# A change to a kernel

A Trainium2 kernel in raw Bass. Each change is traced through the code before it is run; then its result is given, and at the end why.

## The inputs

From the reference program:

~~~python
kernel_name = 'mk_adaln_d1_jaxref_r4_df1b01'
~~~

The reference program's inputs, by name, type and shape:

~~~text
L0_attn_x: float32 [4, 2048, 512]
L0_attn_Wqkv: float32 [1536, 512]
L0_attn_bqkv: float32 [1536]
L0_attn_Wo: float32 [512, 512]
L0_attn_bo: float32 [512]
L0_ffn_gate_weight: float32 [128, 512]
L0_ffn_gate_up_proj: float32 [48, 384, 512]
L0_ffn_down_proj: float32 [48, 512, 192]
L0_ffn_old_to_new: int32 [128]
L0_c: float32 [4, 512]
L0_wmod: float32 [512, 3072]
~~~

## The kernel

This version passes the check below. Parts that the changes do not touch are left out, as marked.

~~~python
from contextlib import ExitStack
import numpy as np
import concourse.bass as bass
from concourse import mybir
F32 = mybir.dt.float32
F32R = mybir.dt.float32r
BF16 = mybir.dt.bfloat16
I32 = mybir.dt.int32
ALU = mybir.AluOpType
ACT = mybir.ActivationFunctionType
AX = mybir.AxisListType
P = 128
NB, T, C, H, HD = 4, 2048, 512, 16, 32
KT = C // P
CH = 512
NCH = T // CH
TPC = CH // P
NT = T // P
GH = P // HD
NG = H // GH
NTOK = NB * T
NOLD, NEW, TOPK = 128, 48, 8
# ... lines 23 to 27 left out
SCALE = float(HD) ** -0.5
# ... lines 29 to 32 left out
K_ID, K_NEG, K_U, K_ONE = 0, 128, 640, 768
# ... lines 34 to 40 stand in the diff
    p = np.arange(P)
# ... lines 42 to 45 left out
    k[:, K_I48:K_I48 + NEW] = np.arange(NEW)
# ... lines 47 to 51 left out
    k[:, K_T4:K_T4 + TPC] = np.arange(TPC)
# ... lines 53 to 58 stand in the diff
    theta = np.power(np.float32(10000.0), (-np.power(np.float32(2.0), d) / np.float32(HD)).astype(np.float32)).astype(np.float32)
    pos = np.arange(1, T + 1, dtype=np.float32)
# ... lines 61 to 63 left out
    return (np.tile(np.concatenate([cos, cos]), (GH, 1)),
            np.tile(np.concatenate([-sin, sin]), (GH, 1)))
def plan():
    tiles = [(qb, c, min(CH, (qb + 1) * P - c * CH)) for qb in range(NT) for c in range(qb // TPC + 1)]
    units = []
    for j in range(NCH):
        units += [(j, kb, 0, False) for kb in range(0, TPC * j, 2)]
        units += [(j, TPC * j, 0, True), (j, TPC * j + 2, 2 * P, True)]
# ... lines 72 to 100 stand in the diff
    def begin(self, n):
        self.base, self.k = n * self.per, 0
    def link(self, ins, passed=None):
# ... lines 104 to 106 left out
        if passed is not None:
            self.eng.sem_inc(passed, 1)
    def end(self):
        assert self.k == self.per, self.k
def adaln_block(nc, x, wqkv, bqk, bv, wo, bo, cT, wmod, gwT, o2n_col, o2n_row, wgu, wdn, cos, sin, kst, out):
    with ExitStack() as ctx:
        sems = []
        def sem(name, bumped=True):
            s = ctx.enter_context(nc.semaphore(name))
            if bumped:
                sems.append(s)
            return s
# ... lines 119 to 122 left out
        otd = dram("otd", [NB, NG, P, T])
        table = dram("table", [NROW, ROW])
        idxd = dram("idxd", [2, NEW * 256], I32)
        at = [0]
        def place(name, shape, dt):
            size = int(np.prod(shape[1:])) * (2 if dt == BF16 else 4)
            t = nc.alloc_sbuf_tensor_at(name, shape, dt, offset=BASE + at[0])
            at[0] += (size + 63) // 64 * 64
            return t
        BASE = (nc.sbuf_base + 63) // 64 * 64
        K = place("consts", [P, NK], F32)
        hT = place("hT", [P, KT, T], F32)
# ... lines 135 to 156 left out
        at[0] = PHASE
        cs = place("cs", [P, 2, T], F32)
        W = place("W", [P, KT, 3 * P], F32)
        bqg = place("bqg", [P, 2], F32)
        bvg = place("bvg", [P, P], F32)
# ... lines 162 to 175 stand in the diff
        at[0] = PHASE
# ... lines 177 to 181 left out
        at[0] = PHASE
# ... lines 183 to 210 left out
        at[0] = PHASE
# ... lines 212 to 226 left out
        PS = ctx.enter_context(nc.psum_tensor("PS", [P, 8, 512], F32))
        S1 = [PS[:, 0], PS[:, 1]]
        S2 = [PS[:, 2:4], PS[:, 4:6]]
        O = [PS[:, 6], PS[:, 7]]
# ... lines 231 to 252 left out
        varC_ready = sem("varC_ready")
# ... lines 254 to 263 stand in the diff
        q_hi = sem("q_hi")
        q_lo = sem("q_lo")
        qk_in = [sem("qk_in0"), sem("qk_in1")]
# ... lines 267 to 272 stand in the diff
        pv_done = sem("pv_done")
        o_rec = sem("o_rec")
        o_norm = sem("o_norm")
        den_inv = sem("den_inv")
        ot_ready = sem("ot_ready")
        ot_out = sem("ot_out")
# ... lines 279 to 316 left out
        d_ps = sem("d_ps")
        wv_ready = sem("wv_ready")
        z_ready = sem("z_ready")
        scat = sem("scat", False)
        ENGINES = 5
        LOADED = 6 * 16
        def wait_apart(eng, sem, value):
            eng.wait_ge(sem, value if sem in (scat, *xg_in) else ONE + value)
            eng.sem_inc(passed, 1)
        def meet(eng, n):
            eng.sem_inc(passed, 1)
# ... lines 328 to 331 left out
        def _(sp):
            for s in sems:
                sp.sem_inc(s, ONE)
# ... lines 335 to 345 left out
            with sp.Fori(0, NB) as b:
                meet(sp, 3 * b + 1)
                with sp.Fori(0, NCH // 2) as jj:
                    for u in range(2):
                        wait_apart(sp, xhat_ready, TPC * (NCH * b + 2 * jj))
                        sp.dma_start(xin[:, u], x[b, 2 * jj + u].rearrange("(t p) c -> p t c", p=P)).then_inc(x_in[u], 16)
# ... lines 352 to 380 stand in the diff
                for i, m in ((0, GA), (2, CB1), (3, SB)):
                    sp.dma_start(rows[:, i], modd[b, m * C:(m + 1) * C].partition_broadcast(P)).then_inc(rows_in, 16)
                with sp.Fori(0, NCH) as j:
# ... lines 384 to 386 left out
                    for g in range(NG):
                        sp.dma_start(otc[:, g], otd[b, g, :, bass.ds(j * CH, CH)]).then_inc(c_in, 16)
                    sp.dma_start(xc[:, :, :], x[b, j].rearrange("(t p) c -> p t c", p=P)).then_inc(c_in, 16)
                    wait_apart(sp, x1_ready, ci + 1)
                    sp.dma_start(out[bass.ds(ci * CH, CH), :].rearrange("(t p) c -> p t c", p=P), x1[:, :, :]).then_inc(c_out, 16)
                    wait_apart(sp, h2_ready, ci + 1)
                    sp.dma_start(table[bass.ds(ci * CH, CH), 0:C].rearrange("(t p) c -> p t c", p=P), h2[:, :, :]).then_inc(c_out, 16)
                    wait_apart(sp, n_sb, ci + 1)
                    sp.dma_start(table[bass.ds(ci * CH, CH), C:ROW].rearrange("(t p) c -> p t c", p=P), gN[:, :, :]).then_inc(g_out, 16)
# ... lines 396 to 398 left out
            wait_apart(sp, slots_sb, 1)
# ... lines 400 to 420 stand in the diff
            nc.gpsimd.memset(tot[:, :], 0.0)
            nc.gpsimd.memset(Racc[:, :, :], 0.0)
            with pool.Fori(0, NB) as b:
                meet(pool, 3 * b + 1)
                with pool.Fori(0, NCH) as j:
                    wait_apart(pool, var_ready, NCH * b + j + 1)
                    nc.gpsimd.tensor_tensor(rsA[:, :], rsA[:, :], K[:, K_MH:K_MH + TPC], ALU.pow).then_inc(rs_done, 1)
                meet(pool, 3 * b + 2)
                nc.gpsimd.memset(QK[3 * HD:3 * HD + 1, :, 1, :].bitcast(F32), 1.0).then_inc(ones_set, 1)
# ... lines 430 to 450 stand in the diff
                wait_apart(pool, gabo, b + 1)
                with pool.Fori(0, NCH) as j:
                    ci = NCH * b + j
                    pool.wait_ge(c_in, ONE + 80 * (ci + 1))
                    nc.gpsimd.tensor_tensor(xc[:, :, :], xc[:, :, :], rows[:, 1:2].broadcast_to([P, TPC, C]), ALU.add).then_inc(xg_ready, 1)
# ... lines 456 to 465 stand in the diff
                    pool.indirect_dma_start(GBr[:, u, f, :], None, gbd[:, :],
                                            bass.IndirectOffsetOnAxis(ap=it[:, u, 1, f:f + 1], axis=0)).then_inc(xg_in[u], 16)
            def scatter(ee, u, first=False):
                for f in range(2):
                    wait_apart(pool, z_ready, 4 * ee + 2 * u + f + 1)
                    if not (first and f == 0):
# ... lines 472 to 488 stand in the diff
        @block.scalar
        def _(act):
            act.wait_ge(consts_in, ONE + 96)
            nc.scalar.activation(ce[:, :, :], csT[:, :, :], ACT.Exp, scale=-1.0).then_inc(silu_e, 1)
            with act.Fori(0, NB) as b:
                meet(act, 3 * b + 1)
                with act.Fori(0, NCH) as j:
                    ci = NCH * b + j
                    act.wait_ge(hT_ps, ONE + ci + 1)
                    for ct in range(KT):
# ... lines 499 to 528 stand in the diff
                    for t in range(TPC):
                        act.wait_ge(t_ps, ONE + TPC * ci + t + 1)
                        nc.scalar.activation(h2T[:, :, t * P:(t + 1) * P], PS[:, 2].rearrange("p (c q) -> p c q", c=KT), ACT.Copy).then_inc(t_sb, 1)
# ... lines 532 to 534 left out
                    nc.scalar.activation(gT[:, :, :], PS[:, 2].rearrange("p (c q) -> p c q", c=TPC), ACT.Copy).then_inc(gt_sb, 1)
                    act.wait_ge(gt_ps, ONE + 2 * ci + 2)
                    nc.scalar.activation(mTb[:, :, :], PS[:, 2].rearrange("p (c q) -> p c q", c=TPC), ACT.Copy).then_inc(gt_sb, 1)
            meet(act, 3 * NB + 1)
            def xt_copy(n):
                for i in range(2):
                    act.wait_ge(xt_ps, ONE + 2 * n + i + 1)
                    act.wait_ge(gu_ps, ONE + 2 * n)
                    nc.scalar.activation(XT[:, i], PS[:, i, 0:2 * CAP].rearrange("p (k s) -> p k s", k=2), ACT.Copy).then_inc(xt_sb, 1)
# ... lines 544 to 553 left out
        def _(pe):
            mm = nc.tensor.matmul
            pe.wait_ge(cs_ready, ONE + 1)
            for m in range(6):
                for k in range(KT):
                    last = mm(PS[0:NB, m], csT[:, k, :], wm[:, k, m * C:(m + 1) * C], start=k == 0, stop=k == KT - 1)
                last.then_inc(mod_ps, 1)
            pe.wait_ge(mod_done, ONE + 1)
            for i in range(2 * KT):
# ... lines 563 to 569 stand in the diff
                    ci = NCH * b + j
                    pe.wait_ge(hT_sb, ONE + KT * ci)
                    for t in range(TPC):
                        pe.wait_ge(xhat_ready, ONE + TPC * ci + t + 1)
                        for ct in range(KT):
                            last = nc.tensor.transpose(PS[:, ct, t * P:(t + 1) * P], xhat[:, t, ct * P:(ct + 1) * P], ident)
# ... lines 576 to 612 stand in the diff
                            u = step[2]
                            j, kb, q0, diag = UNITS[u]
                            n = NU * h + u
                            if u == 0:
# ... lines 617 to 639 stand in the diff
                    ci = NCH * b + j
                    pe.wait_ge(c_in, ONE + 80 * (ci + 1))
                    for t in range(TPC):
                        pe.wait_ge(y_used, ONE + TPC * ci + max(t - 1, 0))
                        for k in range(KT):
                            last = mm(PS[:, t % 2], otc[:, k, t * P:(t + 1) * P], wot[:, k, :], start=k == 0, stop=k == KT - 1)
# ... lines 646 to 710 left out
            def down(n, u, ee):
                pe.wait_ge(h_ready, ONE + n + 1)
                for f in range(2):
                    pe.wait_ge(z_ready, ONE + 2 * n)
                    for q in range(2):
                        last = mm(PS[0:HALF, 4 + f, :], hb[:, q, f * HALF:(f + 1) * HALF], Wd[:, u, q, :], start=q == 0, stop=q == 1)
                    last.then_inc(d_ps, 1)
# ... lines 718 to 732 left out
        def _(dve):
# ... lines 734 to 740 left out
            v.tensor_tensor(csT[:, :, :], csT[:, :, :], ce[:, :, :], ALU.mult).then_inc(cs_ready, 1)
# ... lines 742 to 751 left out
            for m in range(6):
# ... lines 753 to 756 left out
                elif m in (GA, GB):
# ... lines 758 to 761 left out
                    if m == GB:
                        v.tensor_tensor(dst, dst, sgn[:, :], ALU.mult).then_inc(mod_done, 1)
                    else:
                        pre.link(v.tensor_tensor(dst, dst, sgn[:, :], ALU.mult))
# ... lines 766 to 768 left out
            pre.link(v.tensor_copy(modc[:, :, :].rearrange("p b k -> p k b"), PS[:, 6, 0:2 * KT * NB].rearrange("p (k b) -> p k b", b=NB)))
# ... lines 770 to 776 stand in the diff
                    for u in range(2):
# ... lines 778 to 786 left out
                        v.tensor_scalar(rsA[:, :], mvA[:, :, 1], EPS, None, ALU.add).then_inc(var_ready, 1)
                        dve.wait_ge(rs_done, ONE + ci + 1)
                        dve.wait_ge(hT_ps, ONE + ci)
                        for t in range(TPC):
                            last = v.tensor_scalar(xhat[:, t, :], xin[:, u, t, :], mvA[:, t, 0:1], rsA[:, t:t + 1], ALU.subtract, ALU.mult)
                            last.then_inc(xhat_ready, 1)
# ... lines 793 to 822 stand in the diff
                                                       accum_out=part[:, qb, cc:cc + 1]).then_inc(s1_free, 1)
                            else:
# ... lines 825 to 835 stand in the diff
                            nn = NCH * h + j
# ... lines 837 to 848 stand in the diff
                    ci = NCH * b + j
                    c.begin(ci)
                    dve.wait_ge(c_out, ONE + 32 * ci)
                    for t in range(TPC):
                        dve.wait_ge(y_ps, ONE + TPC * ci + t + 1)
                        v.tensor_tensor(x1[:, t, :], PS[:, t % 2], rows[:, 0], ALU.mult).then_inc(y_used, 1)
                    dve.wait_ge(y_used, ONE + TPC * (ci + 1))
                    dve.wait_ge(xg_ready, ONE + ci + 1)
                    v.tensor_tensor(x1[:, :, :], x1[:, :, :], xc[:, :, :], ALU.add).then_inc(x1_ready, 1)
# ... lines 858 to 864 left out
                    v.tensor_scalar(rsC[:, :], mvC[:, :, 1], EPS, None, ALU.add).then_inc(varC_ready, 1)
# ... lines 866 to 876 left out
                    v.tensor_tensor(key[:, :, :], key[:, :, :], lmx[:, :].unsqueeze(2).broadcast_to([P, TPC, NOLD]), ALU.subtract).then_inc(key_ready, 1)
# ... lines 878 to 890 left out
                    v.tensor_tensor(ex[:, :, :], ex[:, :, :], gs[:, :].unsqueeze(2).broadcast_to([P, TPC, NOLD]), ALU.mult).then_inc(g_ready, 1)
# ... lines 892 to 919 left out
                    v.tensor_tensor(Racc[:, :, :].rearrange("p (b g) c -> p b (g c)", g=2), Racc[:, :, :].rearrange("p (b g) c -> p b (g c)", g=2),
                                    PS[:, 5:8], ALU.add).then_inc(r_sb, 1)
# ... lines 922 to 933 left out
            d.link(v.tensor_tensor(emp[:, :, :], emp[:, :, :], K[:, K_DUM:K_DUM + 16].unsqueeze(1).broadcast_to([P, 6, 16]), ALU.mult))
            d.link(v.tensor_tensor(tok1[:, :, :], tok1[:, :, :], emp[:, :, :], ALU.add))
            d.link(v.tensor_scalar(sidx[:, 0], tok1[:, :, :], 1.0, None, ALU.subtract))
            d.link(v.tensor_scalar(sidx[:, 1], sidx[:, 0], 11, None, ALU.logical_shift_right))
# ... lines 938 to 944 stand in the diff
                    g2 = PS[0:HALF, 2, 0:2 * CAP].rearrange("p (k s) -> p k s", k=2)
                    u2 = PS[0:HALF, 3, 0:2 * CAP].rearrange("p (k s) -> p k s", k=2)
                    dve.wait_ge(e_ready, ONE + e + 1)
                    ch.link(v.tensor_scalar(e1[:, :, :], e1[:, :, :], 1.0, None, ALU.add))
                    ch.link(v.reciprocal(e1[:, :, :], e1[:, :, :]))
                    ch.link(v.tensor_tensor(e1[:, :, :], e1[:, :, :], g2, ALU.mult))
                    dve.wait_ge(gu_ps, ONE + 2 * e + 2)
                    dve.wait_ge(d_ps, ONE + 2 * e)
                    v.tensor_tensor(hb[:, :, :], e1[:, :, :], u2, ALU.mult).then_inc(h_ready, 1)
# ... lines 954 to 968 stand in the diff
    def rows_first(w, n):
        return w.reshape(-1, P, n).transpose(1, 0, 2)
    w3 = np.asarray(L0_attn_Wqkv).reshape(3, NG, P, KT, P)
    b3 = np.asarray(L0_attn_bqkv).reshape(3, NG, P)
# ... lines 973 to 1002 left out
~~~

## The check

Each version is built for the chip and then run in the instruction-level simulator with its race detector on. The run must end, and the outputs must be finite and agree with the reference within bounds. A version can fail by a data race, a semaphore race, a deadlock, NaN or inf, wrong values, a read of memory that it has not written, or a refusal by the build. The simulator fills memory that was never written with NaN and refuses most reads of bytes that still belong to an earlier tile.

## Change 1, to the kernel above

~~~diff
--- before.py
+++ after.py
@@ -34,7 +34,8 @@
 K_I48, K_A16, K_B16, K_P1, K_BD, K_DUM, K_T4 = 896, 944, 960, 976, 977, 985, 1001
 K_MH = 1005
 K_MT = 1009
-NK = 1265
+K_M1 = 1265
+NK = 1266
 ONE = 1
 def constants():
     k = np.zeros((P, NK), np.float32)
@@ -53,6 +54,7 @@
     k[:, K_MT:K_MT + P] = NEG
     k[:, K_MT + P:K_MT + 2 * P] = np.where(p[:, None] > p[None, :], NEG, 0.0)
     k[:, K_MH:K_MH + TPC] = -0.5
+    k[:, K_M1] = -1.0
     return k
 def rope_tables():
     d = np.arange(HD // 2, dtype=np.float32)
@@ -72,29 +74,47 @@
     return tiles, units
 TILES, UNITS = plan()
 NTILE, NU = len(TILES), len(UNITS)
-NS1 = GH * (NTILE + 1)
 NS2 = GH * NU
-PER_UNIT = 3
-def schedule():
-    out = [("max", 0, i) for i in range(NTILE)] + [("row", 0)]
-    late = []
+NPROJ = 3 * NCH
+FIRST_USES = NPROJ + NTILE + 1
+GROUP_USES = NPROJ + GH * (NTILE + 1)
+BATCH_USES = FIRST_USES + (NG - 1) * GROUP_USES + (GH - 1) * (NTILE + 1)
+LOADED_AT = 3
+def opening():
+    out = []
+    for j in range(NCH):
+        out += [("proj", 2 * j), ("proj", 2 * j + 1), ("rope", j)]
+        if j:
+            out += [("sum", j - 1), ("split", j - 1)]
+    out += [("vproj", 0), ("sum", NCH - 1), ("split", NCH - 1)] + [("vproj", j) for j in range(1, NCH)]
+    return out + [("max", 0, i) for i in range(NTILE)] + [("row", 0)]
+def attention(more):
+    out, values = [], []
     for h in range(GH):
-        left = [("max", h + 1, i) for i in range(NTILE)] + [("row", h + 1)] if h + 1 < GH else []
+        beside = [[] for _ in range(NU)]
+        if more and h == 2:
+            for j in range(NCH):
+                beside[4 * j + 1].append(("proj", 2 * j))
+                beside[4 * j + 2] += [("proj", 2 * j + 1), ("rope", j)]
+                beside[4 * j + 4].append(("sum", j))
+                beside[min(4 * j + 5, NU - 1)].append(("split", j))
+        if more or h + 1 < GH:
+            for i in range(NTILE):
+                beside[LOADED_AT + i * (NU - LOADED_AT) // NTILE].append(("max", h + 1, i))
+            beside[NU - 1].append(("row", h + 1))
         for u in range(NU):
             out.append(("score", h, u))
-            out += left[:PER_UNIT]
-            left = left[PER_UNIT:]
-            out += late
-            late = []
-            if u:
-                out.append(("value", h, u - 1))
-                if UNITS[u][0] != UNITS[u - 1][0]:
-                    late.append(("norm", h, UNITS[u - 1][0]))
-            elif h:
-                out.append(("value", h - 1, NU - 1))
-                late.append(("norm", h - 1, NCH - 1))
-        assert not left
-    return out + late + [("value", GH - 1, NU - 1), ("norm", GH - 1, NCH - 1)]
+            fill = beside[u]
+            half = (len(fill) + 1) // 2
+            out += fill[:half] + values[:1] + fill[half:] + values[1:]
+            values = [("value", h, u, 0), ("value", h, u, 1)]
+            if u == NU - 1 or UNITS[u + 1][0] != UNITS[u][0]:
+                values.append(("norm", h, UNITS[u][0]))
+    if more:
+        out += [("vproj", 0)] + values + [("vproj", j) for j in range(1, NCH)]
+    else:
+        out += values
+    return out
 class Chain:
     def __init__(self, eng, sem, per):
         self.eng, self.sem, self.per = eng, sem, per
@@ -162,14 +182,12 @@
         part = place("part", [P, NT, NCH], F32)
         mx = place("mx", [P, NT], F32)
         mT = place("mT", [NT, P], F32R)
-        QK = place("QK", [P, GH, 2, T], F32R)
-        st = place("st", [P, 2, 4, CH], F32R)
+        QK = place("QK", [P, 2, 2, T], F32R)
+        st = place("st", [P, 4, T], F32R)
         V = place("V", [P, NT, GH, 2 * HD], F32)
         den = place("den", [P, T], F32)
         ot = place("ot", [P, T], F32)
-        at_pr = at[0]
         Pr = place("Pr", [P, 4, 2, CH], F32)
-        at[0] = at_pr
         qraw = place("qraw", [P, 2, CH], F32)
         qs = place("qs", [P, 2, CH], F32)
         t1 = place("t1", [P, 2, CH], F32)
@@ -254,10 +272,6 @@
         rsC_done = sem("rsC_done")
         w_in = sem("w_in")
         ones_set = sem("ones_set")
-        qk_ps = sem("qk_ps")
-        v_ps = sem("v_ps")
-        v_sb = sem("v_sb")
-        q_raw = sem("q_raw")
         q_shuf = sem("q_shuf")
         rope_mul = sem("rope_mul")
         rope_add = sem("rope_add")
@@ -267,6 +281,7 @@
         s1_ready = sem("s1_ready")
         s1_free = sem("s1_free")
         max_all = sem("max_all")
+        mt_ready = sem("mt_ready")
         mrow_in = sem("mrow_in")
         s2_ready = sem("s2_ready")
         exp_done = sem("exp_done")
@@ -352,29 +367,46 @@
                 meet(sp, 3 * b + 2)
                 sp.dma_start(cs[:, 0], cos).then_inc(w_in, 16)
                 sp.dma_start(cs[:, 1], sin).then_inc(w_in, 16)
-                with sp.Fori(0, NG) as g:
-                    gi = 4 * b + g
-                    wait_apart(sp, v_ps, NCH * gi)
-                    wait_apart(sp, v_sb, NCH * gi)
-                    wait_apart(sp, q_raw, 2 * NCH * gi)
+                def weights(g):
                     sp.dma_start(W[:, :, :], wqkv[g]).then_inc(w_in, 16)
                     sp.dma_start(bqg[:, :], bqk[g]).then_inc(w_in, 16)
                     sp.dma_start(bvg[:, :], bv[g].partition_broadcast(P)).then_inc(w_in, 16)
-                    for j in range(NCH):
-                        wait_apart(sp, q_lo, NCH * gi + j + 1)
-                        wait_apart(sp, pv_done, NS2 * gi)
-                        cols = slice(j * CH, (j + 1) * CH)
-                        s = st[:, j % 2]
-                        for h in range(GH):
-                            own = slice(h * HD, (h + 1) * HD)
-                            for blk, pair in enumerate((s[own, 0::2], s[own, 1:3], s[own, 0::3])):
-                                sp.dma_start(QK[blk * HD:(blk + 1) * HD, h, :, cols].bitcast(F32), pair.bitcast(F32)).then_inc(qk_in[j % 2], 16)
-                    for h in range(GH):
-                        wait_apart(sp, s1_free, NS1 * gi + (NTILE + 1) * (h + 1))
-                        sp.dma_start(QK[3 * HD:3 * HD + 1, h, 0, :].bitcast(F32), mT[:, :].bitcast(F32)).then_inc(mrow_in, 16)
-                    wait_apart(sp, ot_ready, gi + 1)
-                    sp.dma_start(otd[b, g], ot[:, :]).then_inc(ot_out, 16)
-                wait_apart(sp, ot_out, 64 * (b + 1))
+                def stacks(gi, h):
+                    own = slice(h % GH * HD, (h % GH + 1) * HD)
+                    for blk, pair in enumerate((st[own, 0::2], st[own, 1:3], st[own, 0::3])):
+                        sp.dma_start(QK[blk * HD:(blk + 1) * HD, h % 2].bitcast(F32), pair.bitcast(F32)).then_inc(qk_in[h % 2], 16)
+                def max_row(gi, h):
+                    wait_apart(sp, mt_ready, GH * gi + h + 1)
+                    sp.dma_start(QK[3 * HD:3 * HD + 1, h % 2, 0, :].bitcast(F32), mT[:, :].bitcast(F32)).then_inc(mrow_in, 16)
+                def store_head(b, g, gi, h):
+                    own = slice(h * HD, (h + 1) * HD)
+                    wait_apart(sp, ot_ready, NCH * (GH * gi + h + 1))
+                    sp.dma_start(otd[b, g, own], ot[own, :]).then_inc(ot_out, 16)
+                def group(b, g, more):
+                    gi = NG * b + g
+                    wait_apart(sp, s2_ready, NS2 * gi)
+                    stacks(gi, 1)
+                    if more:
+                        wait_apart(sp, s1_free, BATCH_USES * b + GROUP_USES * g + FIRST_USES)
+                        weights(g + 1)
+                    max_row(gi, 1)
+                    for h in range(2, GH + more):
+                        wait_apart(sp, s2_ready, NS2 * gi + NU * (h - 1))
+                        if h == GH:
+                            wait_apart(sp, q_lo, NCH * (gi + 2))
+                        stacks(gi, h)
+                        store_head(b, g, gi, h - 2)
+                        max_row(gi, h)
+                    for h in range(GH - 2 + more, GH):
+                        store_head(b, g, gi, h)
+                weights(0)
+                wait_apart(sp, q_lo, NCH * (NG * b + 1))
+                stacks(NG * b, 0)
+                max_row(NG * b, 0)
+                with sp.Fori(0, NG - 1) as g:
+                    group(b, g, True)
+                group(b, NG - 1, False)
+                wait_apart(sp, ot_out, 16 * GH * NG * (b + 1))
                 meet(sp, 3 * b + 3)
                 sp.dma_start(wot[:, :, :], wo).then_inc(rows_in, 16)
                 sp.dma_start(rows[:, 4], bo.partition_broadcast(P)).then_inc(rows_in, 16)
@@ -400,21 +432,21 @@
             for i in range(2):
                 sp.dma_start(idxd[i].rearrange("(g p b) -> p g b", g=6, p=P), sidx[:, i]).then_inc(slots_out, 16)
             wait_apart(sp, slots_out, 32)
-            def fetch(ee, u, first=False):
-                if not first:
-                    wait_apart(sp, scat, 64 * ee - 32 + 32 * u)
-                    wait_apart(sp, d_ps, 4 * ee - 2 + 2 * u)
+            def fetch(ee, u, before=None):
+                if before is not None:
+                    wait_apart(sp, scat, 64 * before + 32 + 32 * u)
+                    wait_apart(sp, d_ps, 4 * before + 2 + 2 * u)
                 for i in range(2):
                     sp.dma_start(it[:, u, i, :],
                                  idxd[i, bass.ds(ee * 512 + u * 256, CAP)].rearrange("(f p) -> p f", p=HALF),
                                  allow_slow_non_contiguous=True).then_inc(it_in[u], 16)
                 sp.dma_start(Wg[:, u], wgu[2 * ee + u]).then_inc(we_in[u], 16)
                 sp.dma_start(Wd[:, u], wdn[2 * ee + u]).then_inc(we_in[u], 16)
-            fetch(0, 0, first=True)
-            fetch(0, 1, first=True)
-            with sp.Fori(1, NEW // 2) as ee:
-                fetch(ee, 0)
-                fetch(ee, 1)
+            fetch(0, 0)
+            fetch(0, 1)
+            with sp.Fori(0, NEW // 2 - 1) as before:
+                fetch(before + 1, 0, before)
+                fetch(before + 1, 1, before)
         @block.gpsimd
         def _(pool):
             nc.gpsimd.memset(zrow[:, :], 0.0).then_inc(zero_ready, 1)
@@ -430,21 +462,30 @@
                 wait_apart(pool, ones_set, 3 * b + 1)
                 nc.gpsimd.memset(part[:, :, :], -3e38).then_inc(ones_set, 1)
                 nc.gpsimd.memset(V[:, :, :, HD:2 * HD], 1.0).then_inc(ones_set, 1)
-                with pool.Fori(0, NG) as g:
-                    gi = 4 * b + g
-                    for j in range(NCH):
-                        ck = NCH * gi + j
-                        cols = slice(j * CH, (j + 1) * CH)
-                        if j == 0:
-                            pool.wait_ge(w_in, ONE + 32 * (b + 1) + 48 * (gi + 1))
-                        pool.wait_ge(q_raw, ONE + 2 * ck + 2)
-                        pool.wait_ge(q_lo, ONE + ck)
-                        nc.gpsimd.tensor_tensor(t1[:, :, :], qraw[:, :, :], cs[:, 0:1, cols].broadcast_to([P, 2, CH]), ALU.mult).then_inc(rope_mul, 1)
-                        pool.wait_ge(q_shuf, ONE + ck + 1)
-                        nc.gpsimd.tensor_tensor(qs[:, :, :], qs[:, :, :], cs[:, 1:2, cols].broadcast_to([P, 2, CH]), ALU.mult).then_inc(rope_mul, 1)
-                    wait_apart(pool, o_rec, NCH * GH * (gi + 1))
-                    pool.wait_ge(den_inv, ONE + gi + 1)
-                    nc.gpsimd.tensor_tensor(ot[:, :], ot[:, :], den[:, :], ALU.mult).then_inc(ot_ready, 1)
+                def run(gi, steps, rotated):
+                    for step in steps:
+                        if step[0] == "rope":
+                            j = step[1]
+                            ck = NCH * gi + NCH * rotated + j
+                            cols = slice(j * CH, (j + 1) * CH)
+                            pool.wait_ge(q_shuf, ONE + ck + 1)
+                            pool.wait_ge(q_lo, ONE + ck)
+                            nc.gpsimd.tensor_tensor(t1[:, :, :], qraw[:, :, :], cs[:, 0:1, cols].broadcast_to([P, 2, CH]), ALU.mult).then_inc(rope_mul, 1)
+                            nc.gpsimd.tensor_tensor(qs[:, :, :], qs[:, :, :], cs[:, 1:2, cols].broadcast_to([P, 2, CH]), ALU.mult).then_inc(rope_mul, 1)
+                        elif step[0] == "norm":
+                            h, j = step[1:]
+                            own, cols = slice(h * HD, (h + 1) * HD), slice(j * CH, (j + 1) * CH)
+                            n = NCH * GH * gi + NCH * h + j
+                            pool.wait_ge(o_norm, ONE + n + 1)
+                            pool.wait_ge(ot_ready, ONE + n)
+                            nc.gpsimd.tensor_tensor(den[own, cols], den[own, cols], K[own, K_M1:K_M1 + 1].broadcast_to([HD, CH]), ALU.pow).then_inc(den_inv, 1)
+                            pool.wait_ge(o_rec, ONE + n + 1)
+                            pool.wait_ge(den_inv, ONE + n + 1)
+                            nc.gpsimd.tensor_tensor(ot[own, cols], ot[own, cols], den[own, cols], ALU.mult).then_inc(ot_ready, 1)
+                run(NG * b, opening(), 0)
+                with pool.Fori(0, NG - 1) as g:
+                    run(NG * b + g, attention(True), 1)
+                run(NG * b + NG - 1, attention(False), 1)
                 meet(pool, 3 * b + 3)
                 pool.wait_ge(rows_in, ONE + 80 * (b + 1))
                 nc.gpsimd.tensor_tensor(rows[:, 1], rows[:, 0], rows[:, 4], ALU.mult).then_inc(gabo, 1)
@@ -456,10 +497,10 @@
                     wait_apart(pool, varC_ready, ci + 1)
                     nc.gpsimd.tensor_tensor(rsC[:, :], rsC[:, :], K[:, K_MH:K_MH + TPC], ALU.pow).then_inc(rsC_done, 1)
             meet(pool, 3 * NB + 1)
-            def gather(ee, u, first=False):
+            def gather(ee, u, before=None):
                 wait_apart(pool, it_in[u], 32 * (ee + 1))
-                if not first:
-                    wait_apart(pool, z_ready, 4 * ee - 2 + 2 * u)
+                if before is not None:
+                    wait_apart(pool, z_ready, 4 * before + 2 + 2 * u)
                 for f in range(2):
                     pool.indirect_dma_start(X[:, u, f, :], None, table[:, :],
                                             bass.IndirectOffsetOnAxis(ap=it[:, u, 0, f:f + 1], axis=0)).then_inc(xg_in[u], 16)
@@ -472,17 +513,18 @@
                         wait_apart(pool, scat, 64 * ee + 32 * u + 16 * f)
                     pool.indirect_dma_start(out[:, :], bass.IndirectOffsetOnAxis(ap=it[:, u, 0, f:f + 1], axis=0),
                                             z[:, u, f, :], None, compute_op=ALU.add).then_inc(scat, 16)
-            gather(0, 0, first=True)
-            gather(0, 1, first=True)
+            gather(0, 0)
+            gather(0, 1)
             scatter(0, 0, first=True)
-            gather(1, 0)
+            gather(1, 0, 0)
             scatter(0, 1)
-            with pool.Fori(1, NEW // 2 - 1) as ee:
-                gather(ee, 1)
+            with pool.Fori(0, NEW // 2 - 2) as before:
+                ee = before + 1
+                gather(ee, 1, before)
                 scatter(ee, 0)
-                gather(ee + 1, 0)
+                gather(ee + 1, 0, ee)
                 scatter(ee, 1)
-            gather(NEW // 2 - 1, 1)
+            gather(NEW // 2 - 1, 1, NEW // 2 - 2)
             scatter(NEW // 2 - 1, 0)
             scatter(NEW // 2 - 1, 1)
             pool.wait_ge(scat, 32 * NEW)
@@ -499,30 +541,27 @@
                         nc.scalar.activation(hT[:, ct, bass.ds(j * CH, CH)], PS[:, ct], ACT.Identity,
                                              bias=modc[:, b, ct:ct + 1], scale=modc[:, b, KT + ct:KT + ct + 1]).then_inc(hT_sb, 1)
                 meet(act, 3 * b + 2)
-                with act.Fori(0, NG) as g:
-                    gi = 4 * b + g
-                    act.wait_ge(w_in, ONE + 32 * (b + 1) + 48 * (gi + 1))
-                    act.wait_ge(pv_done, ONE + NS2 * gi)
-                    for j in range(NCH):
-                        ck = NCH * gi + j
-                        for i in range(2):
-                            act.wait_ge(qk_ps, ONE + 2 * ck + i + 1)
-                            act.wait_ge(rope_add, ONE + ck)
-                            nc.scalar.activation(qraw[:, i], S2[j % 2][:, i], ACT.Identity, bias=bqg[:, i:i + 1]).then_inc(q_raw, 1)
-                        act.wait_ge(rope_add, ONE + ck + 1)
-                        if j >= 2:
-                            act.wait_ge(qk_in[j % 2], ONE + 384 * gi + 192)
-                        else:
-                            act.wait_ge(qk_in[j % 2], ONE + 384 * gi)
-                        nc.scalar.activation(st[:, j % 2, 0::2], t1[:, :, :], ACT.Copy).then_inc(q_hi, 1)
-                    act.wait_ge(q_lo, ONE + NCH * (gi + 1))
-                    for h in range(GH):
-                        for u, (j, kb, q0, diag) in enumerate(UNITS):
+                def run(gi, steps, split):
+                    for step in steps:
+                        if step[0] == "split":
+                            j = step[1]
+                            cols = slice(j * CH, (j + 1) * CH)
+                            act.wait_ge(rope_add, ONE + NCH * gi + NCH * split + j + 1)
+                            if j == 0:
+                                for i in range(2):
+                                    act.wait_ge(qk_in[i], ONE + 96 * gi + 96 * split)
+                            nc.scalar.activation(st[:, 0::2, cols], t1[:, :, :], ACT.Copy).then_inc(q_hi, 1)
+                        elif step[0] == "score":
+                            h, u = step[1:]
+                            j, kb, q0, diag = UNITS[u]
                             n = NU * h + u
                             act.wait_ge(s2_ready, ONE + NS2 * gi + n + 1)
-                            if n >= 4:
-                                act.wait_ge(pv_done, ONE + NS2 * gi + n - 3)
+                            act.wait_ge(pv_done, ONE + NS2 * gi + max(n - 3, 0))
                             nc.scalar.activation(Pr[:, n % 4, :, q0:CH], S2[n % 2][:, :, q0:CH], ACT.Exp, scale=SCALE).then_inc(exp_done, 1)
+                run(NG * b, opening(), 0)
+                with act.Fori(0, NG - 1) as g:
+                    run(NG * b + g, attention(True), 1)
+                run(NG * b + NG - 1, attention(False), 1)
                 meet(act, 3 * b + 3)
                 with act.Fori(0, NCH) as j:
                     ci = NCH * b + j
@@ -563,7 +602,6 @@
                 m, ct = (SA, i) if i < KT else (CA1, i - KT)
                 last = nc.tensor.transpose(PS[:, 6, i * NB:(i + 1) * NB], mods[:, m * C + ct * P:m * C + (ct + 1) * P], K[0:NB, K_ID:K_ID + NB])
             last.then_inc(modT_ps, 1)
-            order = schedule()
             with pe.Fori(0, NB) as b:
                 meet(pe, 3 * b + 1)
                 with pe.Fori(0, NCH) as j:
@@ -576,37 +614,37 @@
                     last.then_inc(hT_ps, 1)
                 meet(pe, 3 * b + 2)
                 wait_apart(pe, ones_set, 3 * (b + 1))
-                with pe.Fori(0, NG) as g:
-                    gi = 4 * b + g
-                    pe.wait_ge(w_in, ONE + 32 * (b + 1) + 48 * (gi + 1))
-                    for j in range(NCH):
-                        cols = slice(j * CH, (j + 1) * CH)
-                        pe.wait_ge(q_raw, ONE + 2 * (NCH * gi + max(j - 1, 0)))
-                        for i in range(2):
+                def run(b, gi, s1, first, steps, ahead):
+                    n1 = first
+                    for step in steps:
+                        kind, h = step[:2]
+                        if kind in ("proj", "vproj", "max", "row"):
+                            if kind == "proj" and h == 0:
+                                pe.wait_ge(w_in, ONE + 32 * (b + 1) + 48 * (gi + 1 + ahead))
+                            if kind == "max" and step[2] == 0:
+                                pe.wait_ge(qk_in[h % 2], ONE + 96 * gi + 48 * (h // 2 + 1))
+                            if kind == "row":
+                                pe.wait_ge(max_all, ONE + GH * gi + h + 1)
+                            pe.wait_ge(s1_free, ONE + s1 + max(n1 - 1, 0))
+                        if kind == "proj":
+                            j, i = h // 2, h % 2
                             for k in range(KT):
-                                last = mm(S2[j % 2][:, i], W[:, k, i * P:(i + 1) * P], hT[:, k, cols], start=k == 0, stop=k == KT - 1)
-                            last.then_inc(qk_ps, 1)
-                        pe.wait_ge(v_sb, ONE + NCH * gi + max(j - 1, 0))
-                        for t in range(TPC):
-                            for k in range(KT):
-                                last = mm(S1[j % 2][:, t * P:(t + 1) * P], hT[:, k, j * CH + t * P:j * CH + (t + 1) * P],
-                                          W[:, k, 2 * P:3 * P], start=k == 0, stop=k == KT - 1)
-                        last.then_inc(v_ps, 1)
-                    pe.wait_ge(v_sb, ONE + NCH * (gi + 1))
-                    for i in range(2):
-                        pe.wait_ge(qk_in[i], ONE + 384 * (gi + 1))
-                    n1 = 0
-                    for step in order:
-                        kind, h = step[:2]
-                        if kind == "max":
+                                last = mm(S1[n1 % 2], W[:, k, i * P:(i + 1) * P], hT[:, k, j * CH:(j + 1) * CH], start=k == 0, stop=k == KT - 1)
+                            last.then_inc(s1_ready, 1)
+                            n1 += 1
+                        elif kind == "vproj":
+                            for t in range(TPC):
+                                for k in range(KT):
+                                    last = mm(S1[n1 % 2][:, t * P:(t + 1) * P], hT[:, k, h * CH + t * P:h * CH + (t + 1) * P],
+                                              W[:, k, 2 * P:3 * P], start=k == 0, stop=k == KT - 1)
+                            last.then_inc(s1_ready, 1)
+                            n1 += 1
+                        elif kind == "max":
                             qb, c, w = TILES[step[2]]
-                            pe.wait_ge(s1_free, ONE + NS1 * gi + max(n1 - 1, 0))
-                            mm(S1[n1 % 2][:, 0:w], QK[0:3 * HD, h, 0, qb * P:(qb + 1) * P], QK[0:3 * HD, h, 1, c * CH:c * CH + w],
+                            mm(S1[n1 % 2][:, 0:w], QK[0:3 * HD, h % 2, 0, qb * P:(qb + 1) * P], QK[0:3 * HD, h % 2, 1, c * CH:c * CH + w],
                                start=True, stop=True).then_inc(s1_ready, 1)
                             n1 += 1
                         elif kind == "row":
-                            pe.wait_ge(max_all, ONE + GH * gi + h + 1)
-                            pe.wait_ge(s1_free, ONE + NS1 * gi + max(n1 - 1, 0))
                             nc.tensor.transpose(S1[n1 % 2][0:NT, 0:P], mx[:, :], ident).then_inc(s1_ready, 1)
                             n1 += 1
                         elif kind == "score":
@@ -617,23 +655,30 @@
                                 pe.wait_ge(mrow_in, ONE + 16 * (GH * gi + h + 1))
                             pe.wait_ge(exp_done, ONE + NS2 * gi + max(n - 1, 0))
                             for i in range(2):
-                                last = mm(S2[n % 2][:, i, q0:CH], QK[0:3 * HD + 1, h, 1, (kb + i) * P:(kb + i + 1) * P],
-                                          QK[0:3 * HD + 1, h, 0, j * CH + q0:(j + 1) * CH], start=True, stop=not diag)
+                                last = mm(S2[n % 2][:, i, q0:CH], QK[0:3 * HD + 1, h % 2, 1, (kb + i) * P:(kb + i + 1) * P],
+                                          QK[0:3 * HD + 1, h % 2, 0, j * CH + q0:(j + 1) * CH], start=True, stop=not diag)
                                 if diag:
                                     last = mm(S2[n % 2][:, i, q0:q0 + (i + 1) * P], idbf[:, :], mtbf[:, (1 - i) * P:2 * P], start=False, stop=True)
                             last.then_inc(s2_ready, 1)
                         elif kind == "value":
-                            u = step[2]
+                            u, i = step[2:]
                             j, kb, q0, diag = UNITS[u]
                             n = NU * h + u
-                            pe.wait_ge(exp_done, ONE + NS2 * gi + n + 1)
-                            if kb == 0:
-                                pe.wait_ge(o_norm, ONE + NCH * GH * gi + max(NCH * h + j - 1, 0))
-                            for i in range(2):
-                                r = max(kb + i - TPC * j, 0)
-                                last = mm(O[j % 2][0:2 * HD, r * P:CH], V[:, kb + i, h, :], Pr[:, n % 4, i, r * P:CH],
-                                          start=kb + i == 0, stop=kb + i == TPC * (j + 1) - 1)
-                            last.then_inc(pv_done, 1)
+                            if i == 0:
+                                pe.wait_ge(exp_done, ONE + NS2 * gi + n + 1)
+                                if n == 0:
+                                    pe.wait_ge(s1_free, ONE + s1 + first)
+                                if kb == 0:
+                                    pe.wait_ge(o_norm, ONE + NCH * GH * gi + max(NCH * h + j - 1, 0))
+                            r = max(kb + i - TPC * j, 0)
+                            last = mm(O[j % 2][0:2 * HD, r * P:CH], V[:, kb + i, h, :], Pr[:, n % 4, i, r * P:CH],
+                                      start=kb + i == 0, stop=kb + i == TPC * (j + 1) - 1)
+                            if i == 1:
+                                last.then_inc(pv_done, 1)
+                run(b, NG * b, BATCH_USES * b, 0, opening(), 0)
+                with pe.Fori(0, NG - 1) as g:
+                    run(b, NG * b + g, BATCH_USES * b + GROUP_USES * g, FIRST_USES, attention(True), 1)
+                run(b, NG * b + NG - 1, BATCH_USES * b, GROUP_USES * (NG - 1) + FIRST_USES, attention(False), 1)
                 meet(pe, 3 * b + 3)
                 wait_apart(pe, rows_in, 80 * (b + 1))
                 with pe.Fori(0, NCH) as j:
@@ -770,7 +815,6 @@
             pre.end()
             a = Chain(dve, chA, 2)
             c = Chain(dve, chC, 19)
-            order = schedule()
             with dve.Fori(0, NB) as b:
                 meet(dve, 3 * b + 1)
                 with dve.Fori(0, NCH // 2) as jj:
@@ -793,30 +837,40 @@
                         a.end()
                 meet(dve, 3 * b + 2)
                 wait_apart(dve, ones_set, 3 * (b + 1))
-                with dve.Fori(0, NG) as g:
-                    gi = 4 * b + g
-                    dve.wait_ge(w_in, ONE + 32 * (b + 1) + 48 * (gi + 1))
-                    for j in range(NCH):
-                        ck = NCH * gi + j
-                        swap = list(range(HD // 2, HD)) + list(range(HD // 2))
-                        wait_apart(dve, q_raw, 2 * ck + 2)
-                        v.stream_shuffle(qs[:, :, :], qraw[:, :, :], swap).then_inc(q_shuf, 1)
-                        dve.wait_ge(v_ps, ONE + ck + 1)
-                        v.tensor_tensor(V[:, TPC * j:TPC * (j + 1), :, 0:HD],
-                                        S1[j % 2].rearrange("p (t h d) -> p t h d", t=TPC, h=GH),
-                                        bvg[:, :].rearrange("p (h d) -> p h d", h=GH).unsqueeze(1).broadcast_to([P, TPC, GH, HD]),
-                                        ALU.add).then_inc(v_sb, 1)
-                        dve.wait_ge(rope_mul, ONE + 2 * ck + 2)
-                        v.tensor_tensor(t1[:, :, :], t1[:, :, :], qs[:, :, :], ALU.add).then_inc(rope_add, 1)
-                        dve.wait_ge(q_hi, ONE + ck + 1)
-                        dve.wait_ge(rope_add, ONE + ck + 1)
-                        v.tensor_tensor(st[:, j % 2, 1::2], t1[:, :, :], st[:, j % 2, 0::2], ALU.subtract).then_inc(q_lo, 1)
-                    n1 = 0
-                    for step in order:
+                swap = list(range(HD // 2, HD)) + list(range(HD // 2))
+                def run(gi, s1, first, steps, ahead):
+                    n1 = first
+                    for step in steps:
                         kind, h = step[:2]
-                        if kind == "max":
+                        if kind == "proj":
+                            dve.wait_ge(s1_ready, ONE + s1 + n1 + 1)
+                            v.tensor_scalar(qraw[:, h % 2], S1[n1 % 2], bqg[:, h % 2:h % 2 + 1], None, ALU.add).then_inc(s1_free, 1)
+                            n1 += 1
+                        elif kind == "rope":
+                            wait_apart(dve, s1_free, s1 + n1)
+                            v.stream_shuffle(qs[:, :, :], qraw[:, :, :], swap).then_inc(q_shuf, 1)
+                        elif kind == "sum":
+                            ck = NCH * gi + NCH * ahead + h
+                            dve.wait_ge(rope_mul, ONE + 2 * ck + 2)
+                            v.tensor_tensor(t1[:, :, :], t1[:, :, :], qs[:, :, :], ALU.add).then_inc(rope_add, 1)
+                        elif kind == "split":
+                            ck = NCH * gi + NCH * ahead + h
+                            cols = slice(h * CH, (h + 1) * CH)
+                            dve.wait_ge(q_hi, ONE + ck + 1)
+                            dve.wait_ge(rope_add, ONE + ck + 1)
+                            v.tensor_tensor(st[:, 1::2, cols], t1[:, :, :], st[:, 0::2, cols], ALU.subtract).then_inc(q_lo, 1)
+                        elif kind == "vproj":
+                            dve.wait_ge(s1_ready, ONE + s1 + n1 + 1)
+                            if h == 0:
+                                dve.wait_ge(pv_done, ONE + NS2 * gi + NS2 * ahead)
+                            v.tensor_tensor(V[:, TPC * h:TPC * (h + 1), :, 0:HD],
+                                            S1[n1 % 2].rearrange("p (t h d) -> p t h d", t=TPC, h=GH),
+                                            bvg[:, :].rearrange("p (h d) -> p h d", h=GH).unsqueeze(1).broadcast_to([P, TPC, GH, HD]),
+                                            ALU.add).then_inc(s1_free, 1)
+                            n1 += 1
+                        elif kind == "max":
                             qb, cc, w = TILES[step[2]]
-                            wait_apart(dve, s1_ready, NS1 * gi + n1 + 1)
+                            wait_apart(dve, s1_ready, s1 + n1 + 1)
                             if cc == qb // TPC:
                                 v.tensor_tensor_reduce(out=S1[n1 % 2][:, 0:w], in0=S1[n1 % 2][:, 0:w], in1=K[:, K_NEG + CH - w:K_NEG + CH],
                                                        scale=1.0, scalar=-3e38, op0=ALU.add, op1=ALU.max,
@@ -825,11 +879,13 @@
                                 v.reduce_max(part[:, qb, cc:cc + 1], S1[n1 % 2][:, 0:w], AX.X).then_inc(s1_free, 1)
                             n1 += 1
                         elif kind == "row":
-                            dve.wait_ge(s1_free, ONE + NS1 * gi + n1)
+                            dve.wait_ge(s1_free, ONE + s1 + n1)
                             v.reduce_max(mx[:, :], part[:, :, :], AX.X).then_inc(max_all, 1)
                             dve.wait_ge(mrow_in, ONE + 16 * (GH * gi + h))
-                            dve.wait_ge(s1_ready, ONE + NS1 * gi + n1 + 1)
-                            v.tensor_scalar(mT[:, :], S1[n1 % 2][0:NT, 0:P], -1.0, None, ALU.mult).then_inc(s1_free, 1)
+                            dve.wait_ge(s1_ready, ONE + s1 + n1 + 1)
+                            v.tensor_scalar(mT[:, :], S1[n1 % 2][0:NT, 0:P], -1.0, None, ALU.mult).then_inc(mt_ready, 1)
+                            dve.wait_ge(mt_ready, ONE + GH * gi + h + 1)
+                            dve.sem_inc(s1_free, 1)
                             n1 += 1
                         elif kind == "norm":
                             j = step[2]
@@ -837,12 +893,14 @@
                             last_u = max(u for u in range(NU) if UNITS[u][0] == j)
                             dve.wait_ge(pv_done, ONE + NS2 * gi + NU * h + last_u + 1)
                             if nn == 0:
-                                dve.wait_ge(ot_out, ONE + 16 * gi)
+                                dve.wait_ge(ot_out, ONE + 16 * GH * gi)
                             own, cols = slice(h * HD, (h + 1) * HD), slice(j * CH, (j + 1) * CH)
                             v.tensor_copy(ot[own, cols], O[j % 2][0:HD, :]).then_inc(o_rec, 1)
                             v.tensor_copy(den[own, cols], O[j % 2][HD:2 * HD, :]).then_inc(o_norm, 1)
-                    dve.wait_ge(o_norm, ONE + NCH * GH * (gi + 1))
-                    v.reciprocal(den[:, :], den[:, :]).then_inc(den_inv, 1)
+                run(NG * b, BATCH_USES * b, 0, opening(), 0)
+                with dve.Fori(0, NG - 1) as g:
+                    run(NG * b + g, BATCH_USES * b + GROUP_USES * g, FIRST_USES, attention(True), 1)
+                run(NG * b + NG - 1, BATCH_USES * b, GROUP_USES * (NG - 1) + FIRST_USES, attention(False), 1)
                 meet(dve, 3 * b + 3)
                 wait_apart(dve, rows_in, 80 * (b + 1))
                 with dve.Fori(0, NCH) as j:
@@ -938,7 +996,7 @@
             dve.sem_inc(slots_sb, 1)
             d.end()
             ch = Chain(dve, chE, 3)
-            def expert(ee, first=False):
+            def expert(ee, before=None):
                 for u in range(2):
                     e = 2 * ee + u
                     ch.begin(e)
@@ -954,15 +1012,15 @@
                     dve.wait_ge(xg_in[u], 64 * (ee + 1))
                     v.tensor_copy(wv[:, u, :], X[:, u, :, bass.ds(C + 2 * ee + u, 1)].rearrange("p f o -> p (f o)")).then_inc(wv_ready, 1)
                     dve.wait_ge(wv_ready, ONE + e + 1)
-                    if not first:
-                        dve.wait_ge(scat, 64 * ee - 32 + 32 * u)
+                    if before is not None:
+                        dve.wait_ge(scat, 64 * before + 32 + 32 * u)
                     for f in range(2):
                         dve.wait_ge(d_ps, ONE + 2 * e + f + 1)
                         v.scalar_tensor_tensor(z[:, u, f, :], PS[0:HALF, 4 + f, :], wv[:, u, f:f + 1], GBr[:, u, f, :], ALU.mult, ALU.mult).then_inc(z_ready, 1)
                     ch.end()
-            expert(0, first=True)
-            with dve.Fori(1, NEW // 2) as ee:
-                expert(ee)
+            expert(0)
+            with dve.Fori(0, NEW // 2 - 1) as before:
+                expert(before + 1, before)
 _INS = ("x", "wqkv", "bqk", "bv", "wo", "bo", "cT", "wmod", "gwT", "o2n_col", "o2n_row", "wgu", "wdn", "cos", "sin", "kst")
 def laid_out(L0_attn_x, L0_attn_Wqkv, L0_attn_bqkv, L0_attn_Wo, L0_attn_bo, L0_ffn_gate_weight, L0_ffn_gate_up_proj,
              L0_ffn_down_proj, L0_ffn_old_to_new, L0_c, L0_wmod):
~~~

### Trace

1. The diff, hunk by hunk.
 - Constants: column `K_M1` holds -1.0 and NK becomes 1266.
 - Schedule: `schedule()` gives way to `opening()` and `attention(more)`, with the counts FIRST_USES, GROUP_USES and BATCH_USES.
 - SBUF: QK shrinks to two head buffers, st becomes `[P, 4, T]`, and `Pr` no longer overlays `qraw`, `qs`, `t1`.
 - Semaphores: `qk_ps`, `v_ps`, `v_sb`, `q_raw` go; `mt_ready` comes.
 - SP: weights, stacks, max rows and per-head stores are reordered; the expert `fetch` is reindexed.
 - Pool: rope products, `den` by `pow`, `ot` per norm step; gather is reindexed.
 - ScalarE: only the hi split and the exps remain.
 - PE: projections go to S1 (banks 0, 1); each value unit is split in two.
 - DVE: projection evacuation, shuffle, sum, split, V, max, row and norm run from the step lists; expert is reindexed.

2. Space. The constants take 1266*4 = 5064 bytes, padded to 5120, as 5060 was. QK falls 65536 to 32768, st rises 16384 to 32768, and the lost overlay adds 12288. The net is 4096 bytes less, so the placement does not grow.

3. Do the S1 counts agree? NTILE = 4*(1+2+3+4) = 40 and NU = 2+4+6+8 = 20. The opening uses S1 12+40+1 = 53 times, `attention(True)` 12+4*41 = 176, `attention(False)` 3*41 = 123. BATCH_USES = 53+528+123 = 704, which matches. A loop trip adds an even 176, so bank parity `n1 % 2` holds. Use n1 waits for `s1 + n1 - 1` frees, which covers use n1-2 of that bank. PE and DVE walk the same lists with the same first values 0, 53, 581. This closes.

4. Can a head buffer of QK be refilled early? `stacks(gi, h)` follows `wait_apart(sp, s2_ready, NS2 * gi + NU * (h - 1))`, so all scores of head h-2 are complete. For head 4 that is 60 scores, which includes head 2. `stacks(gi, 1)` waits for `NS2 * gi`, the end of head 3 before it. Each stack adds 48, and PE waits for `96 * gi + 48 * (h // 2 + 1)`: 48, 96, then 144 for head 4, which equals the next group's first 48. This closes. The full count is required, as the Trainium skill's DMA page says an intermediate semaphore value shows nothing about which bytes landed.

5. Can st be overwritten while a stack DMA reads it? The split with j == 0 waits on both `qk_in[i]` for `96 * gi + 96 * split`, so all four heads of the group have been copied. SP issues `stacks(gi, 3)` once 40 scores are done, at the start of head 2, and the first split stands at unit 5 of head 2. No cycle forms. Closed.

6. Rope buffers in the opening. `qraw`, `qs`, `t1` are each `[P, 2, CH]`; the 2 is q against k, so there is one copy of each. Running `opening()` by hand:
 - j = 0 gives proj 0, proj 1, rope 0.
 - j = 1 gives proj 2, proj 3, rope 1, then sum 0, split 0.
 - j = 2 gives proj 4, proj 5, rope 2, sum 1, split 1.
 - j = 3 gives proj 6, proj 7, rope 3, sum 2, split 2; then come vproj 0, sum 3 and split 3.

7. DVE over those steps in batch 0.
 - proj 0 and proj 1 write qraw[:, 0] and qraw[:, 1].
 - rope 0 waits for s1_free 2, then `v.stream_shuffle(qs[:, :, :], qraw[:, :, :], swap).then_inc(q_shuf, 1)`.
 - proj 2 waits only `s1_ready` for 3, then writes `qraw[:, 0]`.
 - rope 1 waits only `s1_free` for 4, a count DVE itself raises, then writes all of `qs`.
 - Only after that does sum 0 wait `rope_mul` for 2.

8. Pool over rope 0: `pool.wait_ge(q_shuf, ONE + 1)`, then it reads qraw for t1, then reads and writes qs, raising `rope_mul` to 2. Question: does anything hold DVE's proj 2 or rope 1 behind these two products?
 - PE proj 2 waits `s1_free` for 1, raised by DVE proj 0; its W and hT have no tie to these two products.
 - At this point neither `s1_ready` nor `s1_free` carries these two products.
 - `rope_mul` is first waited on by DVE in sum 0, behind both writes on the queue.
 So the write of qraw[:, 0] by proj 2 and Pool's read of qraw in rope 0 have no order. Neither do DVE's rope 1 write of qs and Pool's read-modify-write of qs. The Trainium skill's architecture page says engines run in parallel and synchronise only through semaphores, so this is a race on shared SBUF.

9. Might the overlap be harmless because Pool always finishes first? Even then the data is wrong: sum 0 computes `t1 + qs` after rope 1 has replaced `qs` with the shuffled chunk 1, not yet multiplied by sin. If Pool did rope 1 before sum 0, t1 would be lost too, but `pool.wait_ge(q_lo, ONE + ck)` with ck = 1 holds it until split 0. The single qs therefore cannot carry chunk 0 to sum 0.

10. Does this stall? Sum 0 needs `rope_mul` 2, which Pool's rope 0 supplies with no wait on DVE beyond q_shuf 1. Then `rope_add` 1, `q_hi` 1 and `q_lo` 1 follow, and Pool takes rope 1. No deadlock comes before the race.

11. The same steps in `attention(True)`: proj 2j at unit 4j+1, rope j at 4j+2, sum j at 4j+4, split j at 4j+5 ahead of the next proj in the same list. At j = 3 sum is at 16 and split at 17. Sum j waits for both Pool products before the next qraw and qs writes, so this part is ordered; only the opening is faulty.

12. V and O. vproj 0 on DVE waits `pv_done` for `NS2 * gi + NS2 * ahead`. PE places the last values after the vproj 0 matmuls, and those values do not need vproj 0 freed, so no cycle. The first value waits `s1_free` for `s1 + first`, which covers all V writes. Closed.

13. ot and den. Pool's pow waits `o_norm`, its product waits `o_rec` and its own `den_inv`, so the same-engine read follows completion. The next group's first norm waits `ot_out` for `16 * GH * gi`; each group stores four heads (0,1,2 then 3, or 0,1 then 2,3). `K[own, K_M1:K_M1 + 1]` starts at den's own partition and is loaded with the constants. The expert rewrite is algebraic: with ee = before + 1, `64 * before + 32` equals `64 * ee - 32`. Closed.

14. Weighing. The unordered qraw write in proj 2 is met first, in the opening of batch 0, with the qs overwrite right behind it; both are absent of any ordering on every schedule. Wrong values would follow too, but the detector meets the unordered pair earlier. The forecast is a data race between DVE and Pool over `qraw` and `qs`.

Verdict before the run: it fails with a data race (chance of passing: 3 in 100).

### Result

The version failed with a data race.

~~~text
RaceCondition: Single-core race (core 0)
WRITE(qraw_85) without proper synchronization with prior op READ(qraw_85) which is Pool instruction #19, but this WRITE is only synchronized with Pool instructions through #18.
Prior Instruction I-853 :  PL TensorTensor wait:S[q_lo]>=R[Pool_tmp_850] out=[dt.float32@t1_87_set:[[1024, 128], [1, 1024]]] in=[dt.float32@qraw_85_set:[[1024, 128], [1, 1024]], dt.float32@cs_72_set:[[4096, 128], [0, 2], [1, 512]]] op=AluOpType.mult  update:S[rope_mul]++1
Current Instruction I-6434 : DVE TensorScalarPtr wait:S[s1_ready]>=R[DVE_tmp_6431] out=[dt.float32@qraw_85_set:[[1024, 128], [1, 512]]] in=[dt.float32@PS_set:[[4096, 128], [1, 512]], dt.float32@bqg_74_set:[[2, 128], [1, 1]]] op0=AluOpType.add reverse0=False op1=AluOpType.bypass reverse1=False apply_transpose=False is_tensor_scalar_addr=False is_scalar_tensor_tensor=False is_tensor_tensor_scan=False negate_second_output=False  update:S[s1_free]++1
~~~

## Trying a fix

Steps 6 to 9 of the trace found it: Pool I-853 is rope 0's product reading `qraw_85`, and DVE I-6434 is proj 2's write, waiting only on `s1_ready`. `opening()` must put sum j and split j before proj 2j+2, since there is one `qraw` and one `qs`.

~~~diff
--- before.py
+++ after.py
@@ -84,8 +84,5 @@
     out = []
     for j in range(NCH):
-        out += [("proj", 2 * j), ("proj", 2 * j + 1), ("rope", j)]
-        if j:
-            out += [("sum", j - 1), ("split", j - 1)]
-    out += [("vproj", 0), ("sum", NCH - 1), ("split", NCH - 1)] + [("vproj", j) for j in range(1, NCH)]
+        out += [("proj", 2 * j), ("proj", 2 * j + 1), ("rope", j), ("vproj", j), ("sum", j), ("split", j)]
     return out + [("max", 0, i) for i in range(NTILE)] + [("row", 0)]
 def attention(more):
~~~

DVE now waits for `rope_mul` 2*ck+2 in sum j before it writes the next `qraw` or `qs`, and `q_lo` holds Pool's next `t1`. The opening still uses S1 12+40+1 = 53 times, in one order for PE and DVE, so counts and parity stay. Vproj j lies between rope and sum and needs nothing from Pool. No cycle appears. The remaining risk is a later fault of this large change that the first race hid. Chance of passing: 84 in 100.

The patched version failed with a data race.

~~~text
RaceCondition: Serialization hazard (Pool instruction with Q7 core 0 reading SBUF partitions 32-47 then Pool instruction with Q7 core 2 reading SBUF partitions 32-47): the earlier instruction is Pool instruction #42 and engine Pool is only synchronized with Pool instructions through #41 when the current instruction issues; two Q7 cores both reading, or both writing, the same 16 SBUF partitions at the same time can corrupt data and hang the Pool engine (seen on trn2 hardware). Make the Pool engine wait for the earlier instruction's completion before it issues the current one.
Earlier instruction:
I-947 :  PL TensorTensor wait:S[den_inv]>=R[Pool_tmp_940] out=[dt.float32@ot_83_set+67072:[[2048, 32], [1, 512]]] in=[dt.float32@ot_83_set+67072:[[2048, 32], [1, 512]], dt.float32@den_82_set+67072:[[2048, 32], [1, 512]]] op=AluOpType.mult  update:S[ot_ready]++1
Current instruction:
[cut]
~~~

### A second try, on top of the first

The first race is gone, and one that it hid shows. Pool #42, I-947, is the `ot` product of norm (1, 3): offset 67072 is partition 32, column 1536. Q7 cores count from the operand's start, so core 0 serves partitions 32-47. The current line is cut, but in `attention(True)` Pool's next step is rope 0 of head 2, whose 128-partition product puts core 2 there. Rope waits for `q_shuf` and `q_lo`, never for `ot_ready`. The change set this off by moving norms onto 32 partitions among the ropes. The reverse slip is also printed: rope 0 and norm (2, 0) share unit 2, and the `pow` waits for no `rope_mul`. Each kind needs the other's full count so far; those two waits in Pool's `run` cover every such switch.

~~~diff
--- before.py
+++ after.py
@@ -461,4 +461,5 @@
                 nc.gpsimd.memset(V[:, :, :, HD:2 * HD], 1.0).then_inc(ones_set, 1)
                 def run(gi, steps, rotated):
+                    turned, normed = 0, 0
                     for step in steps:
                         if step[0] == "rope":
@@ -468,4 +469,6 @@
                             pool.wait_ge(q_shuf, ONE + ck + 1)
                             pool.wait_ge(q_lo, ONE + ck)
+                            pool.wait_ge(ot_ready, ONE + NCH * GH * gi + normed)
+                            turned += 1
                             nc.gpsimd.tensor_tensor(t1[:, :, :], qraw[:, :, :], cs[:, 0:1, cols].broadcast_to([P, 2, CH]), ALU.mult).then_inc(rope_mul, 1)
                             nc.gpsimd.tensor_tensor(qs[:, :, :], qs[:, :, :], cs[:, 1:2, cols].broadcast_to([P, 2, CH]), ALU.mult).then_inc(rope_mul, 1)
@@ -476,4 +479,6 @@
                             pool.wait_ge(o_norm, ONE + n + 1)
                             pool.wait_ge(ot_ready, ONE + n)
+                            pool.wait_ge(rope_mul, ONE + 2 * (NCH * gi + NCH * rotated + turned))
+                            normed += 1
                             nc.gpsimd.tensor_tensor(den[own, cols], den[own, cols], K[own, K_M1:K_M1 + 1].broadcast_to([HD, CH]), ALU.pow).then_inc(den_inv, 1)
                             pool.wait_ge(o_rec, ONE + n + 1)
~~~

Rope 0 of head 2 now waits for `ot_ready` at 16*gi + 8, which includes I-947, and each norm waits for every rope product before it. At the start of `attention`, 2*NCH*(gi + 1) products exist, as the opening supplies the first four ropes of a batch. Both waits name only earlier Pool work, so neither can stall. The risks are a core clash at the phase boundary, behind the `meet` whose lines are left out, or another hidden fault. Chance of passing: 80 in 100.

The patched version passed the check.

The pass confirms both orders in the simulator; the patched version was not run on a chip. The patch cures both faults: the first race's single buffers and the two-core clash. It gives up the opening's overlap of the next projection's evacuation with Pool's rope products, and some Pool overlap between ropes and norms. The `rope_mul` wait before each norm closes a reverse clash that no run reported and none tested alone. The guess about the `meet` rests on left-out lines.

## Why change 1 failed

The first fault breaks the rule that step 8 of the trace cites: engines are ordered only by semaphores. In the kernel before, ScalarE wrote `qraw` after `act.wait_ge(rope_add, ONE + ck)`, which followed both Pool products.

The second fault has another rule, from the run's message: two Q7 cores may not both read, or both write, the same 16 partitions at once. The Trainium skill's GPSIMD page adds that consecutive Pool instructions are no barrier between cores. Before the change, each product in this loop, rope or `ot`, covered all 128 partitions, so a given partition always met the same core. Once norms start at partition 32, 64 or 96, each switch between such a norm and a rope needs the earlier one's completion, by a wait of Pool's own, by one that already carries it or by an explicit drain. The second try says that each kind needs the other's full count, which is more than every switch lacked: before norms (2, 2) and (2, 3), DVE's sums 2 and 3 had already waited for `rope_mul`, and `o_norm` carried that to Pool.

A chip would be harmed by the first fault too: by DVE's own order rope 1 overwrites `qs` before sum 0 reads it, so chunk 0 gets wrong values whatever the timing (not run).

The trace in hindsight. Steps 6 to 8 decided the first result: the opening was listed by hand, and neither `s1_ready` nor `s1_free` was found to carry Pool's two products. Recounted: 53, 176, 123 and 704 uses, and waits of 48, 96 and 144 all hold.

Step 11 is false where it says "only the opening is faulty": it followed the writes of `qraw` and `qs`, but not which core serves a partition when Pool passes from a norm to a rope. Step 13 closed `ot` and `den` by their data alone and missed the same clash.

Step 9's `qs` damage was not reported, as the run stopped first. The patched version's pass supports, in the simulator, what was closed in steps 3, 4, 5 and 12, and the data order of step 13 with its `pow`.

To carry over. When a software pipeline moves the next stage's producer ahead of a consumer, check each single-copy buffer: a wait that carries the other engine's last read must stand before the overwrite on the writer's queue, and a count carries it only if the counted increments follow that read, directly or through another engine's wait, as `rope_add` did in the kernel before. When Pool work is cut to fewer partitions, check also which core serves each partition in neighbouring Pool instructions, and where it changes see that some wait or an explicit drain carries the earlier instruction's completion.
